# A change to a kernel

A Trainium2 kernel in raw Bass. Each change is traced through the code before it is run; then its result is given, and at the end why.

## The inputs

From the reference program:

~~~python
kernel_name = 'mk_recurrent_d2_jaxref_r8_05c400'
~~~

The reference program's inputs, by name, type and shape:

~~~text
L0_attn_X: float32 [4, 1024, 128]
L0_attn_W_qkv: float32 [128, 3072]
L0_attn_W_out: float32 [1024, 128]
L0_ffn_router_w: float32 [8, 128]
L0_ffn_w_fc: float32 [8, 512, 128]
L0_ffn_w_proj: float32 [8, 128, 512]
L0_ffn_shared_fc: float32 [512, 128]
L0_ffn_shared_proj: float32 [128, 512]
L1_attn_dt: float32 [64]
L1_attn_A: float32 [64]
L1_attn_Bmat: float32 [128, 64]
L1_attn_C: float32 [64, 128]
L1_attn_D: float32 [128]
L1_attn_norm_w: float32 [128]
L1_ffn_w_gate: float32 [352, 128]
L1_ffn_w_up: float32 [352, 128]
L1_ffn_w_down: float32 [128, 352]
~~~

## The kernel

This version passes the check below. Parts that the changes do not touch are left out, as marked.

~~~python
import concourse.bass as bass
from concourse import mybir
from contextlib import ExitStack
F32 = mybir.dt.float32
F32R = mybir.dt.float32r
BF16 = mybir.dt.bfloat16
U32 = mybir.dt.uint32
ALU = mybir.AluOpType
ACT = mybir.ActivationFunctionType
AX = mybir.AxisListType
B, T, D = 4, 1024, 128
NT = B * T
P = 128
TILES = NT // P
TPB = T // P
CH = 512
NCH = NT // CH
H, DH = 16, 64
PAIRS = H // 2
RING = 8
ADD0 = 8
E, FF = 8, 512
ROUTED = 2 * NT // CH + E - 1
ROW = D + 1
FT = FF // P
S = 64
INNER = 352
IB = [(0, 128), (128, 128), (256, 96)]
BLK = 16
LN_EPS = 1e-5
# ... lines 31 to 37 stand in the diff
    g.wv_hi = sb("wv_hi", [P, PAIRS, 2 * DH], F32R)
    g.wv_lo = sb("wv_lo", [P, PAIRS, 2 * DH], F32R)
    g.wo = [sb("wo0", [P, D], F32), g.wo_last]
    g.probs = sb("probs", [P, RING, 2, CH], F32)
    g.psum_k = [sb(f"psum_k{h}", [P, 2, CH], F32) for h in range(2)]
    g.mask = sb("mask", [P, 4], F32)
    g.place = sb("place", [P, 2, TILES], U32)
    g.ones = sb("ones", [P, DH], F32)
    g.ones_r = sb("ones_r", [P, P], F32R)
    g.mxw = sb("mxw", [P, 2, DH], F32)
    g.V = [sb(f"V{p}", [P, TPB, 2 * DH], F32) for p in range(2)]
    spare = g.psum_k[0][:, :, :].rearrange("p x c -> p (x c)")
    g.top_i = spare[:, 0:256].bitcast(U32).rearrange("p (t e) -> p t e", e=E)
    g.carry = spare[:, 256:512].rearrange("p (e t) -> p e t", e=E)
    g.before = spare[:, 512:640]
    g.ones_n = spare[:, 640:768]
    g.ratio = spare[:, 768:768 + TILES]
    g.iota8 = spare[:, 800:800 + E]
    g.tile_no = spare[:, 808:808 + ROUTED]
    g.row_no = spare[:, 840:841]
    g.attn_w_in = sem("attn_w_in")
    g.preset = sem("preset")
    g.w_staged = sem("w_staged")
# ... lines 61 to 68 stand in the diff
    stats = sb("ln_stats", [P, 2, TPB, 6], F32)
    mv = sb("ln_mean_var", [P, B, TPB, 2], F32)
    var_eps = sb("ln_var_eps", [P, B, TPB], F32)
    rstd = sb("ln_rstd", [P, B, TPB], F32)
    nbias = sb("ln_nbias", [P, B, TPB], F32)
    mhalf = sb("ln_mhalf", [P, TPB], F32)
    minus = sb("ln_minus", [P, TPB], F32)
    rw_raw = sb("rw_raw", [P, E], F32)
    rw = sb("rw", [P, 2, E], F32R)
    logits = sb("logits", [P, TILES, E], F32)
    top = sb("top", [P, TILES, 8], F32)
    gap = sb("gap", [P, TILES], F32)
    ps_t = [pb(f"ps_t{i}", [P, TPB * P]) for i in range(2)]
    ps_lg = [pb(f"ps_lg{i}", [P, TPB * 2 * E]) for i in range(2)]
    w_gu = sb("w_gu", [P, 6, D], F32)
# ... lines 84 to 117 left out
    with nc.Block() as block:
        @block.sync
        def _(sp):
            for b in range(B):
                sp.dma_start(x_tok[:, tiles(b), :], g.inp["X"][b].rearrange("(n p) d -> p n d", p=P)).then_inc(x_in[b], 16)
                if b == 0:
                    for dst, src in ((g.ident, "ident_d"), (rw_raw, "router_wT"), (g.iota8, "iota8_d"), (g.before, "before_d"),
                                     (g.tile_no, "tile_no_d"), (g.row_no, "row_no_d")):
                        sp.dma_start(dst[:, :], g.inp[src]).then_inc(consts_in, 16)
                    sp.dma_start(g.carry[:, :, :], g.inp["carry_d"]).then_inc(consts_in, 16)
            for k, src in enumerate((g.inp["w_gate_d"], g.inp["w_up_d"])):
                for j, (lo, n) in enumerate(IB):
                    sp.dma_start(w_gu[0:n, 3 * k + j, :], src[lo:lo + n, :]).then_inc(w1_in, 16)
            sp.dma_start(w_dn[:, :], g.inp["w_down_d"]).then_inc(w1_in, 16)
            sp.dma_start(g.qkv[:, :, :, :], g.inp["qkv_d"]).then_inc(g.attn_w_in, 16)
# ... lines 133 to 135 left out
            rows, blank_rows = (t.rearrange("(k p n) d -> k p (n d)", k=4, p=P) for t in (g.rows, g.inp["blank_d"]))
            for k in range(4):
                sp.dma_start(rows[k], blank_rows[k]).then_inc(blank, 16)
# ... lines 139 to 142 left out
        @block.gpsimd
        def _(pool):
            nc.gpsimd.memset(mhalf[:, :], -0.5).then_inc(mh_done, 1)
            nc.gpsimd.memset(minus[:, :], -1.0).then_inc(mh_done, 1)
            nc.gpsimd.memset(g.sT[:, :], 0.0).then_inc(g.preset, 1)
            nc.gpsimd.memset(g.ones_r[:, :].bitcast(F32), 1.0).then_inc(g.preset, 1)
            nc.gpsimd.memset(g.mxw[:, :, :], 0.0).then_inc(g.preset, 1)
            nc.gpsimd.memset(g.V[1][:, TPB - 2:TPB, :], 0.0).then_inc(g.preset, 1)
            nc.gpsimd.memset(g.ones[:, :], 1.0).then_inc(g.preset, 1)
            pool.wait_ge(mh_done, 2)
            for b in range(B):
                pool.wait_ge(var_done, b + 1)
                nc.gpsimd.tensor_tensor(rstd[:, b, :], var_eps[:, b, :], mhalf[:, :], ALU.pow).then_inc(rstd_done, 1)
                nc.gpsimd.tensor_tensor(nbias[:, b, :], mv[:, b, :, 0], minus[:, :], ALU.mult).then_inc(rstd_done, 1)
# ... lines 157 to 164 stand in the diff
            for k in range(2):
                val = W1[k].rearrange("p (n k) -> p n k", k=BLK)
                pool.wait_ge(w1_grid, k + 1)
                nc.gpsimd.tensor_tensor(val, val, w_s[k][:, :].unsqueeze(2).to_broadcast(val.shape), ALU.mult).then_inc(w1_done, 1)
        @block.scalar
        def _(act):
            def normalise(b):
                act.wait_ge(rstd_done, 3 * b + 3)
                for t in range(TPB):
                    x = x_tok[:, b * TPB + t, :]
                    ins = nc.scalar.activation(x, x, ACT.Identity, scale=rstd[:, b, t:t + 1], bias=nbias[:, b, t:t + 1])
                ins.then_inc(xn_done, 1)
            def high(b):
                act.wait_ge(xt_ready, b + 1)
                nc.scalar.activation(g.xh[:, cols(b)], ps_t[b % 2][:, :], ACT.Copy).then_inc(hi_done, 1)
            normalise(0)
            normalise(1)
            high(0)
            normalise(2)
            high(1)
            normalise(3)
            high(2)
# ... lines 187 to 194 stand in the diff
            high(3)
            act.wait_ge(w1_zero, 3)
            act.wait_ge(w1T_ready, 1)
            for k in range(2):
                nc.scalar.activation(wT[:, k * INNER:(k + 1) * INNER], ps_t[0][:, k * CH:k * CH + INNER], ACT.Copy)
            for j, (lo, n) in enumerate(IB):
                ins = nc.scalar.activation(wT[0:n, 2 * INNER + j * D:2 * INNER + (j + 1) * D], ps_t[1][0:n, j * P:(j + 1) * P], ACT.Copy)
            ins.then_inc(w1T_done, 1)
            act.wait_ge(gap_done, B)
            nc.scalar.activation(g.ratio[:, :], gap[:, :], ACT.Exp)
        @block.vector
        def _(v):
            n = 0
            def step(ins):
# ... lines 209 to 223 left out
            def low(b):
                v.wait_ge(hi_done, b + 1)
                nc.vector.tensor_tensor(g.xl[:, cols(b)], ps_t[b % 2][:, :], g.xh[:, cols(b)].bitcast(F32), ALU.subtract).then_inc(lo_done, 1)
            def two_largest(b):
# ... lines 228 to 235 left out
                nc.vector.tensor_tensor(gap[:, r], top[:, r, 1], top[:, r, 0], ALU.subtract).then_inc(gap_done, 1)
# ... lines 237 to 245 left out
            nc.vector.tensor_tensor(rw[:, 1, :], rw_raw[:, :], rw[:, 0, :].bitcast(F32), ALU.subtract).then_inc(rw_done, 1)
# ... lines 247 to 313 left out
def layer0_handed_on(nc, ctx, g):
    sb, pb, sem = g.scope(ctx)
    g.y_row = [sb(f"e_y_row{s}", [P, CH // P, D], F32) for s in range(4)]
    g.den, g.rden, g.raw, g.attn = [y[:, :, :].rearrange("p t d -> p (t d)") for y in g.y_row]
    x_raw = sb("e_x_raw", [P, 4 * (CH // P) * ROW], F32)
    g.x_raw = [x_raw[:, s * (CH // P) * ROW:(s + 1) * (CH // P) * ROW] for s in range(4)]
    g.V_next = x_raw[:, 0:TPB * 4 * DH].rearrange("p (t d) -> p t d", d=4 * DH)
# ... lines 321 to 324 left out
def load_rows(nc, sp, g, tile, s):
    dst = g.x_raw[s].rearrange("p (t d) -> p t d", d=ROW)
    sp.dma_start(dst, g.rows[bass.ds(tile * CH, CH), :].rearrange("(n p) d -> p n d", p=P)).then_inc(g.x_tile_in[s], 16)
def load_weights(nc, sp, g, first, w, s):
    sp.dma_start(w.bitcast(F32), g.w_split[bass.ds(first, P), :]).then_inc(g.w_tile_in[s], 16)
def layer1_early(nc, ctx, g):
    sb, pb, sem = g.scope(ctx)
# ... lines 332 to 385 left out
        ins = nc.vector.tensor_tensor(x, x, g.x_rest[b - 2], ALU.add)
# ... lines 387 to 389 left out
        ins = nc.vector.bn_stats(g.stats[:, b % 2, t, :], g.x1[:, b * TPB + t, :])
# ... lines 391 to 393 left out
        ins = nc.vector.bn_aggr(g.mv[:, b % 2, t, :], g.stats[:, b % 2, t, :])
# ... lines 395 to 420 left out
        ins = nc.scalar.activation(normalised(g, i)[:, 0, :], g.x1[:, i, :], ACT.Identity, scale=g.rstd[:, b % 2, t:t + 1],
                                   bias=g.nbias[:, b % 2, t:t + 1])
    ins.then_inc(g.xn_done, 1)
def expert_tiles(nc, ctx, g):
    sb, pb, sem = g.scope(ctx)
    NS = 4
    NTI = ROUTED + NCH
# ... lines 428 to 506 left out
    def tail(lag, n):
        last = NTI * n // NS
        return [divmod(k, n) for k in range(last - lag, last)]
# ... lines 510 to 519 left out
    with nc.Block() as block:
        @block.sync
        def _(sp):
            def rows(i, s):
# ... lines 524 to 527 left out
            def weights(i, s):
                first = sp.value_load(g.tile_w[0:1, bass.ds(at(i, s), 1)], min_val=0, max_val=(E - 1) * P)
                if not (isinstance(i, int) and i == 0):
                    sp.wait_ge(down_done, NH + (at(i, s) - NS + 1) * FT)
                load_weights(nc, sp, g, first, w[s][:, :], s)
# ... lines 533 to 541 left out
            for s in range(2, NS):
                rows(0, s)
# ... lines 544 to 548 left out
            with sp.Fori(*LOOP) as i:
                for s in range(NS):
                    rows(i, s)
                    weights(i, s)
            for u in range(LOOP[1] * NS, ROUTED):
                rows(*divmod(u, NS))
# ... lines 555 to 565 left out
        def _(pe):
# ... lines 567 to 617 left out
            def last_output():
                pe.wait_ge(last_attn, 1)
                for x in range(2):
                    rows = slice(x * DH, (x + 1) * DH)
                    ins = nc.tensor.matmul(ps_y[rows, :], g.wo_last[:, rows], g.attn, start=True, stop=True)
# ... lines 623 to 650 left out
            rows = tail(3, NS)
            token_rows(*rows.pop(0))
            for n, (i, q) in enumerate(tail(LAG, NB)):
# ... lines 654 to 657 left out
                if q % FT == 0:
                    token_rows(*rows.pop(0))
            token_rows(*rows.pop(0))
        @block.scalar
        def _(act):
            def tokens(i, s):
                act.wait_ge(xt_ready, at(i, s) + 1)
                nc.scalar.activation(x_hi[s % NX][:, :], ps_x[:, :], ACT.Copy).then_inc(xhi_done, 1)
# ... lines 666 to 669 left out
            def high(i, q):
                act.wait_ge(sq_done, NZ + i * NB + q + 1)
                act.wait_ge(down_done, i * NB + q + 1)
                nc.scalar.activation(h_hi[:, q % NH, :], r2[:, q % NH, :], ACT.Copy).then_inc(hi_done, 1)
            def result(i, s):
                act.wait_ge(down_done, NH + (at(i, s) + 1) * FT)
                act.wait_ge(y_ready, at(i, s) + 1)
                nc.scalar.activation(oT[s % NO][:, :], ps_o[s % NO][:, :], ACT.Copy).then_inc(o_done, 1)
            def token_rows(i, s):
# ... lines 679 to 681 left out
                nc.scalar.activation(y_row[s][:, :, :].rearrange("p t d -> p (t d)"), ps_y[:, :], ACT.Copy).then_inc(y_done, 1)
# ... lines 683 to 686 left out
            def shared_high():
                act.wait_ge(ws_in, 16)
                nc.scalar.activation(ws[:, 0:2 * FF], ws_raw[:, :], ACT.Copy).then_inc(wshi_done, 1)
# ... lines 690 to 729 left out
        def _(pool):
            def store(i, s):
# ... lines 732 to 734 left out
                for t in range(CH // P):
                    nc.gpsimd.indirect_dma_start(g.results[:, :], bass.IndirectOffsetOnAxis(ap=y_at[s][:, t, 0:1], axis=0),
# ... lines 737 to 760 left out
        def _(v):
            def tokens(i, s):
                v.wait_ge(xhi_done, at(i, s) + 1)
                nc.vector.tensor_tensor(x_lo[s % NX][:, :], ps_x[:, :], x_hi[s % NX][:, :].bitcast(F32), ALU.subtract).then_inc(xlo_done, 1)
# ... lines 765 to 773 left out
            def low(i, q):
                v.wait_ge(hi_done, i * NB + q + 1)
                nc.vector.tensor_tensor(h_lo[:, q % NH, :], r2[:, q % NH, :], h_hi[:, q % NH, :].bitcast(F32), ALU.subtract).then_inc(lo_done, 1)
# ... lines 777 to 791 left out
            def shared_low():
                v.wait_ge(wshi_done, 1)
                nc.vector.tensor_tensor(ws[:, 2 * FF:4 * FF], ws_raw[:, :], ws[:, 0:2 * FF].bitcast(F32), ALU.subtract).then_inc(wslo_done, 1)
# ... lines 795 to 822 left out
            def last_inverse(part):
                cols = slice(part * P, (part + 1) * P)
                nc.vector.reciprocal(g.rden[:, cols], g.den[:, cols]).then_inc(last_rden, 1)
# ... lines 826 to 837 left out
            last = tail(3, NS)
            weighted(*last[0])
# ... lines 840 to 842 left out
            weighted(*last[1])
# ... lines 844 to 846 left out
            weighted(*last[2])
            gated(NCH - 2)
            gated(NCH - 1)
def layer0_attention(nc, ctx, g):
    sb, pb, sem = g.scope(ctx)
    N = B * PAIRS
    KT = T // P
    STEPS = 2 * KT
    VISITS = STEPS // 2
    SCALE = DH ** -0.5
    QW = 2 * FF * E // N
    QUARTERS = 2 * FF // QW
    EARLY = 3
    PARTS = 4
    ADDS = KT - 1
    P0 = 2
    PRESETS = 5
    LATE_PRESETS = 7
    HEADS = [slice(x * DH, (x + 1) * DH) for x in range(2)]
    qkv, wout, w_hi, w_lo, wv_hi, wv_lo, wo = g.qkv, g.wout, g.w_hi, g.w_lo, g.wv_hi, g.wv_lo, g.wo
    probs, psum_k, mask, ones, ones_r, mxw, V = g.probs, g.psum_k, g.mask, g.ones, g.ones_r, g.mxw, g.V
    w_in, preset, w_staged, wlo_staged, add_done = g.attn_w_in, g.preset, g.w_staged, g.wlo_staged, g.add_done
# ... lines 869 to 874 stand in the diff
    den, rden, raw, attn = g.den, g.rden, g.raw, g.attn
    mxh = sb("mxh", [P, 2, 4, 2], F32)
    warm = sb("warm", [P, 1], F32)
    x_rows = sb("x_rows", [P, 2, ROW], F32)
    we = sb("we_raw", [P, QW], F32)
    we_hi = sb("we_hi", [P, QW], F32R)
    we_lo = sb("we_lo", [P, QW], F32R)
    at_rows = sb("at_rows", [P, 2, 1], U32)
    count = sb("count", [P, E], U32)
    starts = sb("starts", [P, E], F32)
    ring = [probs[:, k, :, :].rearrange("p x c -> p (x c)") for k in (1, 2)]
    spare = iter([ring[0][:, k * 256:(k + 1) * 256] for k in range(4)] +
                 [ring[1][:, a:b] for a, b in ((0, 256), (256, 512), (512, 512 + ROUTED * E), (768, 832), (832, 896),
                                                           (896, 896 + ROUTED), (928, 960), (960, 968), (968, 976))])
    pick = [next(spare).rearrange("p (t e) -> p t e", e=E) for k in range(2)]
    picks = next(spare).rearrange("p (t e) -> p t e", e=E)
    in_tile = next(spare).rearrange("p (e t) -> p e t", e=E)
    base = next(spare).rearrange("p (e t) -> p e t", e=E)
    row = next(spare).rearrange("p (t e) -> p t e", e=E)
    past = next(spare).rearrange("p (t e) -> p t e", e=E)
    pos_f = next(spare).rearrange("p (k t) -> p k t", k=2)
    top_f = next(spare).rearrange("p (t k) -> p t k", k=2)
    owner = next(spare)
    total = next(spare)
    fills = next(spare)
    ends = next(spare)
    ones_n = g.ones_n
    ps_s = [pb(f"ps_s{i}", [P, 2, CH]) for i in range(2)]
    ps_m = pb("ps_m", [P, 2, CH])
# ... lines 904 to 909 stand in the diff
    m_ready = sem("m_ready")
    m_done = sem("m_done")
    mx_done = sem("mx_done")
    shift_done = sem("shift_done")
    x_ready = sem("x_ready")
    hi_done = sem("qk_hi_done")
    xa_done = sem("xa_done")
    xv_done = sem("xv_done")
    rden_done = sem("rden_done")
    picked = sem("picked")
    scattered = sem("scattered")
    attn_done = sem("attn_done")
    xs_in = sem("xs_in")
    we_in = sem("we_in")
# ... lines 924 to 934 left out
    VISIT = [("out0", "K0"), ("den1", "Q0"), ("max1", "V0"), ("K1",), ("out1",), ("den0", "Q1"), ("max0", "V1"), ()]
    LATE = ("K1", "out1")
    LIST = [name for names in VISIT for name in names]
    FIRST = ["K0", "Q0", "K1", "Q1", "V0", "V1", "V2", "max0", "V3"]
    ps_n = [ps_s[1][:, k, 0:TILES * E] for k in range(2)]
# ... lines 940 to 943 left out
    READ = {"a": xa_done, "v": xv_done}
# ... lines 945 to 952 left out
    def max_bank(unit, i):
        k = unit * KT + i if isinstance(unit, int) else KT + EARLY
        return ps_s[0] if k < KT + EARLY and k % 2 else ps_m
# ... lines 956 to 966 left out
    def added(t):
        hf, kt = divmod(t, KT)
        return hf * ADDS + max(kt, 1)
    def maximum(t):
        unit, i = divmod(t + KT + EARLY, KT)
# ... lines 972 to 974 left out
    def pairs(eng):
        with eng.Fori(0, N // 2) as i:
            for par in range(2):
                yield i * 2 + par, par
    with nc.Block() as block:
        @block.sync
        def _(sp):
            def move(p):
                sp.dma_start(V[p][:, :, :], V_next[:, :, p * 2 * DH:(p + 1) * 2 * DH]).then_inc(v_moved[p], 16)
            def expert_part(n):
                rows, col = bass.ds(n // QUARTERS * P, P), n % QUARTERS * QW
                sp.wait_ge(we_lo_done, n + 1)
                sp.dma_start(g.w_split[rows, bass.ds(col, QW)], we_hi[:, :].bitcast(F32)).then_inc(we_out, 16)
                sp.dma_start(g.w_split[rows, bass.ds(col + 2 * FF, QW)], we_lo[:, :].bitcast(F32)).then_inc(we_out, 16)
            def load_part(n):
                sp.dma_start(we[:, :], g.inp["experts_d"][bass.ds(n // QUARTERS * P, P), bass.ds(n % QUARTERS * QW, QW)]).then_inc(we_in, 16)
# ... lines 991 to 993 left out
            with sp.Fori(0, N // 2) as i:
# ... lines 995 to 997 left out
                batch = bass.ds((n + 2) // PAIRS % B * T, T)
# ... lines 999 to 1012 left out
            sp.wait_ge(m_ready, KT + EARLY + N * STEPS)
            sp.wait_ge(xv_done, reads(N - 1, "Q1"))
            first = [sp.value_load(g.tile_w[0:1, s:s + 1], min_val=0, max_val=(E - 1) * P) for s in range(2)]
            load_weights(nc, sp, g, first[0], g.w_first[0][:, :], 0)
            load_rows(nc, sp, g, 1, 1)
            load_weights(nc, sp, g, first[1], g.w_first[1][:, :], 1)
        @block.tensor
        def _(pe):
# ... lines 1021 to 1031 left out
            def projection(n, name, b):
                bank_free(n, name)
                if name == "K0":
                    pe.wait_ge(w_staged, 1 if n is None else n + 2)
                    pe.wait_ge(wlo_staged, 1 if n is None else n + 2)
                c = "QKV".index(name[0])
                tok = bass.ds(b * T + int(name[1]) * CH, CH)
                out = bank(n, name)[:, :]
                nc.tensor.matmul(out, w_hi[:, c, :], g.xh[:, tok], start=True, stop=False)
                nc.tensor.matmul(out, w_hi[:, c, :], g.xl[:, tok], start=False, stop=False)
                nc.tensor.matmul(out, w_lo[:, c, :], g.xh[:, tok], start=False, stop=True).then_inc(x_ready, 1)
            def v_rows(n, name, par):
                bank_free(n, name)
                two = int(name[1]) + (par * 2 if n is not None else 0)
                if n is None:
                    hi, lo, w = g.xh, g.xl, slice(0, 2)
                else:
                    hi, lo, w = xs_hi, xs_lo, bass.ds((n // 2 + 1) % (PAIRS // 2) * 2, 2)
                    if two == 0:
                        pe.wait_ge(xs_in, n // 2 * 32 + 32)
                for t in range(2):
                    tok = slice((two * 2 + t) * P, (two * 2 + t + 1) * P)
                    out = bank(n, name)[:, t * 4 * DH:(t + 1) * 4 * DH]
                    nc.tensor.matmul(out, hi[:, tok], wv_hi[:, w, :].rearrange("p a d -> p (a d)"), start=True, stop=False)
                    nc.tensor.matmul(out, hi[:, tok], wv_lo[:, w, :].rearrange("p a d -> p (a d)"), start=False, stop=False)
                    ins = nc.tensor.matmul(out, lo[:, tok], wv_hi[:, w, :].rearrange("p a d -> p (a d)"), start=False, stop=True)
                ins.then_inc(x_ready, 1)
            def max_rows(n, name):
                bank_free(n, name)
                pe.wait_ge(mx_done, 1 if n is None else n * 2 + (2 if name == "max1" else 3))
                for x, rows in enumerate(HEADS):
                    ins = nc.tensor.matmul(bank(n, name)[rows, 0:P], mxw[:, x, :], g.ident[:, :], start=True, stop=True)
                ins.then_inc(x_ready, 1)
            def denominators(n, name):
                hf = int(name[3])
                bank_free(n, name)
                pe.wait_ge(add_done, ADD0 + n * 2 * ADDS + (0 if hf else ADDS))
                for x, rows in enumerate(HEADS):
                    ins = nc.tensor.matmul(ps_x[rows, :], ones[:, :], psum_k[hf][:, x, :], start=True, stop=True)
                ins.then_inc(x_ready, 1)
            def out_projection(n, name, par):
                hf = int(name[3])
                bank_free(n, name)
                pe.wait_ge(attn_done, n * 2 + (2 if hf else 1))
                for rows in HEADS:
                    ins = nc.tensor.matmul(ps_x[rows, :], wo[1 - par][:, rows], attn[:, :], start=True, stop=True)
                ins.then_inc(x_ready, 1)
            def row_max(unit, i, par, hf):
                kh, t = divmod(i, 4)
                m = max_bank(unit, i)
                if m is ps_s[0] or isinstance(unit, int):
                    if unit * KT + i >= 2:
                        pe.wait_ge(m_done, unit * KT + i - 1)
                else:
                    pe.wait_ge(m_done, unit * KT + i)
                q = hf * CH + t * P
                for x, rows in enumerate(HEADS):
                    ins = nc.tensor.matmul(m[:, x, :], q_hi[par][rows, q:q + P], k_hi[par][rows, kh * CH:(kh + 1) * CH],
                                           start=True, stop=True)
                ins.then_inc(m_ready, 1)
            def scores(n, par, t):
                hf, kt = divmod(t, KT)
# ... lines 1094 to 1109 stand in the diff
                    pe.wait_ge(p_done, P0 + n * STEPS + t + 1)
                for x, rows in enumerate(HEADS):
                    ins = nc.tensor.matmul(ps_v[rows, :], V[par][:, kt, rows], probs[:, t % RING, x, :],
                                           start=kt == 0, stop=kt == KT - 1)
                if kt == KT - 1:
                    ins.then_inc(v_ready, 1)
            def item(n, par, name, b):
                if name[0] == "V":
                    v_rows(n, name, par)
                elif name[:3] == "max":
                    max_rows(n, name)
                elif name[:3] == "den":
                    denominators(n, name)
                elif name[:3] == "out":
                    out_projection(n, name, par)
                else:
                    projection(n, name, b)
            def first(*names):
# ... lines 1128 to 1133 left out
            first("K0", "Q0")
# ... lines 1135 to 1138 left out
            for k, left in enumerate((g.before, ones_n)):
                nc.tensor.matmul(ps_n[k], left[:, :], picks[:, :, :].rearrange("p t e -> p (t e)"), start=True, stop=True).then_inc(n_ready, 1)
            first_max(0, 1)
            first("K1")
            first_max(0, 2, 3)
            first("Q1")
            pe.wait_ge(hi_done, rounded(None, "K1"))
            first_max(0, 4, 5, 6, 7)
            first("V0", "V1", "V2", "max0")
            pe.wait_ge(hi_done, rounded(None, "Q1"))
            first_max(1, *range(EARLY))
            first("V3")
            pe.wait_ge(preset, LATE_PRESETS)
            pe.wait_ge(xv_done, AHEAD["v"])
# ... lines 1153 to 1158 stand in the diff
                    p = t // 2
                    unit, i = maximum(t)
                    other = 1 - par if unit > 1 else par
                    if t == KT - EARLY:
                        pe.wait_ge(hi_done, rounded(n, "Q0"))
                    if t == KT - EARLY + KT // 2:
                        pe.wait_ge(hi_done, rounded(n, "K1"))
                    if t == STEPS - EARLY:
                        pe.wait_ge(hi_done, rounded(n, "Q1"))
                    if t % 2 == 0:
                        row_max(n * 2 + unit, i, other, unit % 2)
                        scores(n, par, t)
# ... lines 1171 to 1176 stand in the diff
                    if p == 0:
                        values(n - 1, 1 - par, STEPS - 2, True)
                        values(n - 1, 1 - par, STEPS - 1, True)
                    else:
                        if p == 1:
                            pe.wait_ge(raw_done, n * 2 + 1)
                            pe.wait_ge(v_moved[par], n // 2 * 16 + 16)
                        if p == VISITS // 2 + 1:
                            pe.wait_ge(raw_done, n * 2 + 2)
                        values(n, par, t - 3, False)
                        values(n, par, t - 2, False)
                    for name in VISIT[p]:
                        if name in LATE or name != VISIT[p][0]:
                            item(n, par, name, b)
            item(N, 0, LAST[0], 0)
            values(N - 1, 1, STEPS - 2, False)
            values(N - 1, 1, STEPS - 1, False)
            for name in LAST[1:]:
                item(N, 0, name, 0)
        @block.scalar
# ... lines 1197 to 1204 stand in the diff
                    return
                act.wait_ge(x_ready, nth(n, name))
                if name[0] in "KQ":
                    nc.scalar.activation((k_hi if name[0] == "K" else q_hi)[par][:, chunk(name)], bank(n, name)[:, :], ACT.Copy).then_inc(hi_done, 1)
                elif name[0] == "V":
                    two = int(name[1]) + (0 if n is None else 2 - 2 * par)
                    rows = V_next[:, two * 2:two * 2 + 2, :].rearrange("p t d -> p (t d)")
                    if n is not None and two == 0:
                        act.wait_ge(v_moved[1], n // 2 * 16 + 16)
                    nc.scalar.activation(rows, bank(n, name)[:, :], ACT.Copy).then_inc(xa_done, 1)
                else:
                    nc.scalar.activation(den[:, :], ps_x[:, :], ACT.Copy).then_inc(xa_done, 1)
            def expert_part(n):
                act.wait_ge(we_in, n * 16 + 16)
                if not (isinstance(n, int) and n == 0):
                    act.wait_ge(we_out, n * 32)
                nc.scalar.activation(we_hi[:, :], we[:, :], ACT.Copy).then_inc(we_hi_done, 1)
            def keep_values(k):
                act.wait_ge(v_ready, k)
                nc.scalar.activation(raw[:, :], ps_v[:, :], ACT.Copy).then_inc(raw_done, 1)
            act.wait_ge(preset, PRESETS)
            nc.scalar.activation(warm[:, :], ones[:, 0:1], ACT.Exp)
            act.sem_inc(p_done, P0)
# ... lines 1228 to 1236 stand in the diff
                    act.wait_ge(s_ready, n * STEPS + t + 1)
                    if t >= RING:
                        act.wait_ge(add_done, ADD0 + n * 2 * ADDS + added(t - RING))
                    else:
                        act.wait_ge(add_done, ADD0 + n * 2 * ADDS + added(t + STEPS - RING) - 2 * ADDS)
# ... lines 1242 to 1249 stand in the diff
                        act.wait_ge(attn_done, n * 2 + 2)
                        keep_values(n * 2 + 2)
                    for name in VISIT[p][1:]:
                        read(n, name, 1 - par)
                    if p == VISITS // 2:
                        expert_part(n)
                    if p == VISITS - 1:
                        stage(n, par)
            keep_values(N * 2 + 1)
            read(N, "den1", 0)
        @block.gpsimd
        def _(pool):
            nc.gpsimd.memset(ones_n[:, :], 1.0).then_inc(ones_n_done, 1)
            nc.gpsimd.memset(probs[:, 0, :, :], 0.0).then_inc(preset, 1)
            nc.gpsimd.memset(probs[:, RING - 2:RING, :, :], 0.0).then_inc(preset, 1)
# ... lines 1265 to 1271 stand in the diff
                nc.gpsimd.tensor_copy(at_rows[:, :, :], g.pos[:, :, bass.ds(n, 1)]).then_inc(picked, 1)
            def scatter(k):
                nc.gpsimd.indirect_dma_start(g.rows[:, :], bass.IndirectOffsetOnAxis(ap=at_rows[:, k, 0:1], axis=0),
                                             x_rows[:, k, :], None).then_inc(scattered, 16)
            pool.wait_ge(pos_done, 1)
            take(0)
            pool.wait_ge(routed, 2)
            for n, par in pairs(pool):
                for t in range(STEPS):
                    hf, kt = divmod(t, KT)
                    if t == 1:
                        pool.wait_ge(picked, n * 3 + 3)
                    if kt == 1:
                        pool.wait_ge(x_ready, nth(n, "den1") if hf else nth(n, "den0") - len(LIST))
                    if kt:
                        pool.wait_ge(p_done, P0 + n * STEPS + t + 1)
                        if kt > 1:
                            pool.wait_ge(add_done, ADD0 + n * 2 * ADDS + hf * ADDS + kt - 1)
                        acc = psum_k[hf][:, :, :]
                        nc.gpsimd.tensor_tensor(acc, probs[:, (t - 1) % RING, :, :] if kt == 1 else acc,
                                                probs[:, t % RING, :, :], ALU.add).then_inc(add_done, 1)
# ... lines 1293 to 1299 stand in the diff
        @block.vector
        def _(v):
            def row_max(unit, i):
                kh, t = divmod(i, 4)
                v.wait_ge(m_ready, unit * KT + i + 1)
                if i == 0 and not (isinstance(unit, int) and unit == 0):
                    v.wait_ge(mx_done, unit)
                nc.vector.tensor_reduce(mxh[:, kh, t, :], max_bank(unit, i)[:, :, :], AX.X, ALU.max).then_inc(m_done, 1)
                if i == KT - 1:
                    v.wait_ge(m_done, unit * KT + KT)
                    nc.vector.tensor_reduce(mxw[:, :, 0:4], mxh[:, :, :, :].rearrange("p k t x -> p x t k"), AX.X, ALU.max).then_inc(mx_done, 1)
            def low(n, name, par):
                hi, lo = (k_hi, k_lo) if name[0] == "K" else (q_hi, q_lo)
                v.wait_ge(hi_done, rounded(n, name))
                nc.vector.tensor_tensor(lo[par][:, chunk(name)], bank(n, name)[:, :], hi[par][:, chunk(name)].bitcast(F32), ALU.subtract).then_inc(xv_done, 1)
            def shifts(n, name):
                hf = int(name[3])
                v.wait_ge(x_ready, nth(n, name))
                nc.vector.tensor_tensor(shift[hf][:, :].rearrange("p (j q) -> p j q", j=4),
                                        bank(n, name)[:, 0:P].unsqueeze(1).to_broadcast([P, 4, P]),
                                        mask[:, :].unsqueeze(2).to_broadcast([P, 4, P]), ALU.mult).then_inc(shift_done, 1)
                v.wait_ge(shift_done, 1 if n is None else n * 2 + (2 if hf else 3))
                v.sem_inc(xv_done, 1)
            def inverse(n, hf, part):
                cols = slice(part * P, (part + 1) * P)
                v.wait_ge(xa_done, reads(n, f"den{hf}"))
                ins = nc.vector.reciprocal(rden[:, cols], den[:, cols])
                if part == PARTS - 1:
                    ins.then_inc(rden_done, 1)
            def expert_part(n):
                v.wait_ge(we_hi_done, n + 1)
                nc.vector.tensor_tensor(we_lo[:, :], we[:, :], we_hi[:, :].bitcast(F32), ALU.subtract).then_inc(we_lo_done, 1)
            def normalise(n, hf):
                k = n * 2 + (1 if hf else 2)
# ... lines 1334 to 1336 left out
            def add_out(n, name):
                pair = (n + N - 1) % N
                v.wait_ge(x_ready, nth(n, name))
                tok = bass.ds(pair // PAIRS * T + int(name[3]) * CH, CH)
# ... lines 1341 to 1355 left out
            def tiles_of_experts():
# ... lines 1357 to 1365 left out
                step(nc.vector.tensor_tensor(starts[:, :], ends[:, :], fills[:, :], ALU.subtract))
            def first_rows():
                step(nc.vector.scalar_tensor_tensor(base[:, :, :], starts[:, :].unsqueeze(2).to_broadcast([P, E, TILES]), float(CH),
                                                    base[:, :, :], ALU.mult, ALU.add))
                step(nc.vector.tensor_tensor(base[:, :, :], base[:, :, :], in_tile[:, :, :], ALU.subtract))
# ... lines 1371 to 1413 left out
            first_max(1, *range(EARLY))
            shares()
            for n, par in pairs(v):
                nxt = 1 - par
# ... lines 1418 to 1481 left out
def layer1(nc, ctx, g):
    sb, pb, sem = g.scope(ctx)
# ... lines 1484 to 1559 left out
    def rows(b):
# ... lines 1561 to 1566 left out
    def first(c):
        return c == 0
    def last(c):
# ... lines 1570 to 1589 left out
    with nc.Block() as block:
        @block.sync
        def _(sp):
            def inputs(b):
                sp.dma_start(g.x_rest[b - 2].rearrange("p (n d) -> p n d", d=D), g.inp["X"][b].rearrange("(n p) d -> p n d", p=P)).then_inc(g.x_in[b], 16)
            for dst, src in ((bmat, g.inp["Bmat_d"]), (cmat, g.inp["C_d"]), (drow, g.inp["D_d"]), (nw, g.inp["norm_w_d"])):
                sp.dma_start(dst[:, :], src).then_inc(c_in, 16)
# ... lines 1597 to 1609 left out
        def _(pool):
            def scaled(out, q, n):
                s, _, val, m = q
                nb = val.shape[1]
                nc.gpsimd.tensor_tensor(val[:, :, :], val[:, :, :], m[:, :, :], ALU.subtract).then_inc(grid_done, 1)
                pool.wait_ge(grid_done, n + 1)
                return nc.gpsimd.tensor_tensor(out, val[:, :, :], s[:, :].unsqueeze(2).to_broadcast([P, nb, BLK]), ALU.mult)
            def quantised_input(c, end, n, q=q_x):
                pool.wait_ge(q_step, end)
                if not first(c):
# ... lines 1620 to 1640 left out
            def body(c):
                n = streams_before(c)
                if not first(c):
                    pool.wait_ge(hT_ready, c)
                for i, end in enumerate((A_END,) if last(c) else (A_END, 2 * QL if no_input(c) else B_END)):
# ... lines 1646 to 1655 left out
        def _(act):
            def rms_rows(b):
                act.wait_ge(xn_done, b + 1)
                act.wait_ge(rstd_step, RS * b + RS)
                for t in range(TPB):
                    ins = nc.scalar.activation(u[:, t, :], normalised(g, b * TPB + t)[:, 0, :], ACT.Copy, scale=rrms[:, b % 2, t:t + 1])
                ins.then_inc(u_done, 1)
            def normed_T(b):
                act.wait_ge(uT_ready, b + 1)
                nc.scalar.activation(uT[:, :], ps_d[:, :], ACT.Copy, scale=nw[:, 0:1]).then_inc(uT_done, 1)
            def state_inputs(b):
                act.wait_ge(up_ready, b + 1)
                r = slice(b % 2 * S, (b % 2 + 1) * S)
                nc.scalar.activation(ud[r, b // 2, :], ps_d[r, :], ACT.Copy, scale=g.dts[r, 0:1]).then_inc(ud_done, 1)
            def input_T(c):
                act.wait_ge(xT_ready, c + 1)
                nc.scalar.activation(xqT[:, :], ps_x, ACT.Copy).then_inc(xqT_done, 1)
            def gates(c, half):
                for t in range(half * HT, (half + 1) * HT):
                    act.wait_ge(gu_ready, c * TC + t + 1)
                    if not first(c) or t >= 2:
# ... lines 1677 to 1681 left out
            def hidden_T(c):
                act.wait_ge(hT_ready, c + 1)
                for j, (lo, n) in enumerate(IB):
                    ins = nc.scalar.activation(hqT[0:n, j, :], ps_h[j][0:n, :], ACT.Copy)
                ins.then_inc(hT_done, 1)
            def gate(c):
                act.wait_ge(dn_ready, c + 1)
                if not first(c):
                    act.wait_ge(pr2_done, c)
                nc.scalar.activation(g1[:, :], ps_x, ACT.Silu).then_inc(g1_done, 1)
            def recurrence(c):
                act.wait_ge(y_ready, c + 1)
                nc.scalar.activation(g.sT[:, c * CH:(c + 1) * CH], ps_h[c % 2], ACT.Copy).then_inc(y_done, 1)
            def last_hidden_T(k):
                cols = slice(k * HC, (k + 1) * HC)
                act.wait_ge(hT_ready, LAST + 1 + k)
                for j, (lo, n) in enumerate(IB):
                    ins = nc.scalar.activation(hqT[0:n, j, cols], ps_h[j][0:n, cols], ACT.Copy)
# ... lines 1700 to 1718 left out
            def body(c):
# ... lines 1720 to 1733 left out
                if not last(c):
# ... lines 1735 to 1739 left out
                if not first(c):
# ... lines 1741 to 1745 left out
                if first(c):
# ... lines 1747 to 1754 left out
                if last(c):
                    gate(c - 1)
                if last(c) or not recurrences_last(c):
# ... lines 1758 to 1765 left out
        def _(v):
# ... lines 1767 to 1773 left out
            def hidden(c, t):
                v.wait_ge(sg_done, c * TC + t + 1)
                nc.vector.tensor_tensor(h[:, bass.ds(c % 2, 1), t, :].rearrange("p a i -> p (a i)"),
# ... lines 1777 to 1795 left out
            def scaled_half(q):
                s, _, val, m = q
                nb = val.shape[1]
                step(nc.vector.tensor_tensor(val[:, :, :], val[:, :, :], m[:, :, :], ALU.subtract))
                nc.vector.tensor_tensor(hq[:, HT:TC, :].rearrange("p t (n k) -> p (t n) k", k=BLK), val[:, :, :],
                                        s[:, :].unsqueeze(2).to_broadcast([P, nb, BLK]), ALU.mult).then_inc(hq_last_done, 1)
            def halves(c):
                return ((h[:, bass.ds(c % 2, 1), i * HT:(i + 1) * HT, :].rearrange("p a t (n k) -> p (a t n) k", k=BLK),
                         *(a[:] for a in q_h[i])) for i in range(2))
            def body(c):
# ... lines 1806 to 1813 left out
                if first(c):
# ... lines 1815 to 1818 left out
                if not last(c):
                    hidden(c + 1, 0)
                step_A(1, 1)
                if not last(c):
# ... lines 1823 to 1830 left out
                if not last(c):
# ... lines 1832 to 1836 left out
                if not first(c):
# ... lines 1838 to 1841 left out
                for j, k in enumerate((0, 1, 2, 3, 5, 6)):
# ... lines 1843 to 1848 left out
                    if k == 0 and not last(c):
# ... lines 1850 to 1854 left out
            def gated(c):
                v.wait_ge(y_done, c + 1)
                v.wait_ge(g1_done, c + 1)
                if not first(c):
                    v.wait_ge(o_done, c)
                nc.vector.tensor_tensor(pr2[:, :], g.sT[:, bass.ds(c * CH, CH)], g1[:, :], ALU.mult).then_inc(pr2_done, 1)
# ... lines 1861 to 1878 left out
        def _(pe):
# ... lines 1880 to 1898 left out
            def gate_up(c, half):
                pe.wait_ge(xqT_done, c + 1)
                for t in range(half * HT, (half + 1) * HT):
                    if not first(c) or t >= 2:
# ... lines 1903 to 1941 left out
            def body(c):
                if not last(c):
# ... lines 1944 to 1946 left out
                if not first(c):
# ... lines 1948 to 1957 left out
                if first(c):
# ... lines 1959 to 2011 left out
        def sb(name, shape, dt):
            return ctx.enter_context(nc.sbuf_tensor(name, shape, dt))
        def pb(name, shape):
            return ctx.enter_context(nc.psum_tensor(name, shape, F32))
        def sem(name):
            return ctx.enter_context(nc.semaphore(name))
        return sb, pb, sem
def program(nc, args, out):
# ... lines 2020 to 2022 left out
    g.rows = nc.dram_tensor("rows", (ROUTED * CH, ROW), F32, kind="Internal").ap()
# ... lines 2024 to 2027 left out
        sb, pb, sem = g.scope(ctx)
# ... lines 2029 to 2053 left out
def layouts(np, a):
# ... lines 2055 to 2060 left out
    wq = a["L0_attn_W_qkv"].reshape(D, PAIRS, 2 * DH, 3)
    carry = np.ones((P, E, TILES), np.float32)
    carry[:, :, 0] = 0.0
    blank = np.zeros((ROUTED * CH, ROW), np.uint32)
    blank[:, D] = 2 * NT + np.arange(ROUTED * CH)
    mask = np.zeros((2, DH, 4), np.float32)
    for j in range(4):
        mask[:, j, j] = -1.0
    return {
        "X": c(a["L0_attn_X"]),
        "ident_d": np.eye(P, dtype=np.float32),
        "iota8_d": c(np.broadcast_to(np.arange(E, dtype=np.float32), (P, E))),
        "router_wT": c(a["L0_ffn_router_w"].T),
        "before_d": np.triu(np.ones((P, P), np.float32), 1),
        "carry_d": carry,
        "tile_no_d": c(np.broadcast_to(np.arange(ROUTED, dtype=np.float32), (P, ROUTED))),
# ... lines 2077 to 2083 stand in the diff
        "blank_d": blank.view(np.float32),
        "dt_d": c(np.tile(a["L1_attn_dt"], 2).reshape(P, 1)),
        "A_d": c(np.tile(a["L1_attn_A"], 2).reshape(P, 1)),
        "Bmat_d": c(a["L1_attn_Bmat"]),
        "C_d": c(np.concatenate([a["L1_attn_C"]] * 2)),
        "D_d": c(np.tile(a["L1_attn_D"], CH // P).reshape(1, CH)),
        "norm_w_d": c(a["L1_attn_norm_w"].reshape(D, 1)),
        "w_gate_d": c(a["L1_ffn_w_gate"]),
        "w_up_d": c(a["L1_ffn_w_up"]),
        "w_down_d": c(a["L1_ffn_w_down"]),
    }
def kernel(**inputs):
    import numpy as np
    import concourse.bacc as bacc
    from concourse.bass_utils import run_bass_kernel_spmd as run
# ... lines 2099 to 2107 left out
~~~

## The check

Each version is built for the chip and then run in the instruction-level simulator with its race detector on. The run must end, and the outputs must be finite and agree with the reference within bounds. A version can fail by a data race, a semaphore race, a deadlock, NaN or inf, wrong values, a read of memory that it has not written, or a refusal by the build. The simulator fills memory that was never written with NaN and refuses most reads of bytes that still belong to an earlier tile. The race detector takes semaphore waits and drains, with what follows from them, as order. Queue order serves between TensorE's matmuls and transposes, except in the row-tile case below; on another engine it does not order a compute instruction's write after an earlier compute instruction's read, whatever the distance. It also counts as data races, when nothing orders them, two engines on one PSUM bank and 32-partition quadrant, reads included; two matmuls from different row tiles of one tiling mode into one bank and quadrant; and two Pool instructions in which different Q7 cores both read or both write the same 16 partitions, the cores being counted from each operand's start partition. A wait on an engine's compute instruction covers its earlier compute instructions. Most reads of SBUF or PSUM bytes last written under another tensor's name are refused, padding included.

## Change 1, to the kernel above

~~~diff
--- before.py
+++ after.py
@@ -31,7 +31,7 @@
 RMS_EPS = 1e-6
 def attention_early(nc, ctx, g):
     sb, pb, sem = g.scope(ctx)
-    g.qkv = sb("qkv_raw", [P, PAIRS, 3, 2 * DH], F32)
+    g.qkv = sb("qkv_raw", [P, 3, PAIRS, 2 * DH], F32)
     g.wout = sb("wout_raw", [P, PAIRS, D], F32)
     g.w_hi = sb("w_hi", [P, 2, 2 * DH], F32R)
     g.w_lo = sb("w_lo", [P, 2, 2 * DH], F32R)
@@ -61,8 +61,7 @@
     g.wlo_staged = sem("wlo_staged")
     g.add_done = sem("add_done")
 def rest_of_w_qkv(nc, g, src):
-    nc.gpsimd.tensor_tensor(g.w_lo[:, :, :].rearrange("p c d -> p (c d)"), src,
-                            g.w_hi[:, :, :].rearrange("p c d -> p (c d)").bitcast(F32), ALU.subtract).then_inc(g.wlo_staged, 1)
+    nc.gpsimd.tensor_tensor(g.w_lo[:, :, :], src, g.w_hi[:, :, :].bitcast(F32), ALU.subtract).then_inc(g.wlo_staged, 1)
 def layer0_norm_and_router(nc, ctx, g):
     sb, pb, sem = g.scope(ctx)
     x_tok = g.x_tok[:, :].rearrange("p (n d) -> p n d", d=D)
@@ -157,8 +156,8 @@
                 pool.wait_ge(rstd_done, 3 * b + 2)
                 nc.gpsimd.tensor_tensor(nbias[:, b, :], nbias[:, b, :], rstd[:, b, :], ALU.mult).then_inc(rstd_done, 1)
             pool.wait_ge(g.w_staged, 1)
-            nc.gpsimd.tensor_tensor(g.wv_lo[:, :, :], g.qkv[:, :, 2, :], g.wv_hi[:, :, :].bitcast(F32), ALU.subtract)
-            rest_of_w_qkv(nc, g, g.qkv[:, 0, 0:2, :].rearrange("p c d -> p (c d)"))
+            nc.gpsimd.tensor_tensor(g.wv_lo[:, :, :], g.qkv[:, 2, :, :], g.wv_hi[:, :, :].bitcast(F32), ALU.subtract)
+            rest_of_w_qkv(nc, g, g.qkv[:, 0:2, 0, :])
             for k in range(2):
                 pool.wait_ge(w1_step, 11 + k)
                 nc.gpsimd.tensor_tensor(W1[k], W1[k], w_m[k][:, :], ALU.subtract).then_inc(w1_grid, 1)
@@ -187,8 +186,8 @@
             act.wait_ge(g.attn_w_in, 64)
             nc.scalar.activation(g.wo[0][:, :], g.wout[:, 0, :], ACT.Copy)
             nc.scalar.activation(g.wo[1][:, :], g.wout[:, 1, :], ACT.Copy)
-            nc.scalar.activation(g.wv_hi[:, :, :], g.qkv[:, :, 2, :], ACT.Copy)
-            nc.scalar.activation(g.w_hi[:, :, :], g.qkv[:, 0, 0:2, :], ACT.Copy).then_inc(g.w_staged, 1)
+            nc.scalar.activation(g.wv_hi[:, :, :], g.qkv[:, 2, :, :], ACT.Copy)
+            nc.scalar.activation(g.w_hi[:, :, :], g.qkv[:, 0:2, 0, :], ACT.Copy).then_inc(g.w_staged, 1)
             for k in range(2):
                 act.wait_ge(w1_step, 7 + k)
                 nc.scalar.activation(w_m[k][:, :], W1[k], ACT.Abs).then_inc(w1_size, 1)
@@ -869,6 +868,7 @@
     even = [w[:, k * T:(k + 1) * T] for w in g.w_first for k in range(2)]
     k_hi, k_lo, q_hi, q_lo = ([even[k], sb(f"{name}1", [P, T], F32R)] for k, name in enumerate(("k_hi", "k_lo", "q_hi", "q_lo")))
     shift = [sb(f"shift{h}", [P, CH], F32R) for h in range(2)]
+    shift_all = qkv[:, 2, :, :].rearrange("p a d -> p (a d)").rearrange("p (x c) -> p x c", c=CH)
     V_next = g.V_next
     xs_hi = sb("xs_hi", [P, T], F32R)
     xs_lo = sb("xs_lo", [P, T], F32R)
@@ -904,6 +904,8 @@
     ps_v = pb("ps_v", [P, CH])
     ps_x = pb("ps_x", [P, CH])
     s_ready = sem("s_ready")
+    spread_ready = sem("spread_ready")
+    seeded = sem("seeded")
     p_done = sem("p_done")
     v_ready = sem("v_ready")
     raw_done = sem("raw_done")
@@ -1094,16 +1096,17 @@
                 keys, qs = slice(kt * P, (kt + 1) * P), slice(hf * CH, (hf + 1) * CH)
                 if t == 0:
                     pe.wait_ge(xv_done, n * PER["v"] + AHEAD["v"] - 1)
-                if kt == 0:
-                    pe.wait_ge(shift_done, n * 2 + hf + 1)
-                pe.wait_ge(p_done, P0 + n * STEPS + t - 1)
+                pe.wait_ge(seeded, n * STEPS + t + 1)
                 o = ps_s[t % 2]
-                for lhs, rhs, first, last in ((k_hi, q_hi, True, False), (k_lo, q_hi, False, False), (k_hi, q_lo, False, False)):
+                for lhs, rhs in ((k_hi, q_hi), (k_lo, q_hi), (k_hi, q_lo)):
                     for x, rows in enumerate(HEADS):
-                        nc.tensor.matmul(o[:, x, :], lhs[par][rows, keys], rhs[par][rows, qs], start=first, stop=last)
+                        ins = nc.tensor.matmul(o[:, x, :], lhs[par][rows, keys], rhs[par][rows, qs], start=False, stop=True,
+                                               skip_group_check=True)
+                ins.then_inc(s_ready, 1)
+            def spread(hf, k):
                 for x, rows in enumerate(HEADS):
-                    ins = nc.tensor.matmul(o[:, x, :], ones_r[rows, :], shift[hf][rows, :], start=False, stop=True)
-                ins.then_inc(s_ready, 1)
+                    ins = nc.tensor.matmul(ps_s[k][:, x, :], ones_r[rows, :], shift[hf][rows, :], start=True, stop=True)
+                return ins
             def values(n, par, t, seen):
                 hf, kt = divmod(t, KT)
                 if not seen:
@@ -1153,6 +1156,10 @@
             pe.wait_ge(n_read, 1)
             for x, rows in enumerate(HEADS):
                 nc.tensor.matmul(ps_v[rows, :], ones[:, :], probs[:, 0, x, :], start=True, stop=False)
+            pe.wait_ge(shift_done, 1)
+            pe.wait_ge(m_done, KT + EARLY - 1)
+            spread(0, 1)
+            spread(0, 0).then_inc(spread_ready, 1)
             for n, par in pairs(pe):
                 b = (n + 1) // PAIRS % B
                 for t in range(STEPS):
@@ -1171,6 +1178,10 @@
                         continue
                     scores(n, par, t)
                     row_max(n * 2 + unit, i, other, unit % 2)
+                    if t % KT == KT - 1:
+                        pe.wait_ge(shift_done, n * 2 + t // KT + 2)
+                        pe.wait_ge(p_done, P0 + n * STEPS + t)
+                        spread(1 - t // KT, 0).then_inc(spread_ready, 1)
                     for name in VISIT[p][:1]:
                         if name not in LATE:
                             item(n, par, name, b)
@@ -1197,8 +1208,7 @@
         def _(act):
             def stage(n, par):
                 nc.scalar.activation(wo[1 - par][:, :], wout[:, bass.ds((n + 1) % PAIRS, 1), :].rearrange("p a d -> p (a d)"), ACT.Copy)
-                nc.scalar.activation(w_hi[:, :, :].rearrange("p c d -> p (c d)"),
-                                     qkv[:, bass.ds((n + 2) % PAIRS, 1), 0:2, :].rearrange("p a c d -> p (a c d)"),
+                nc.scalar.activation(w_hi[:, :, :], qkv[:, 0:2, bass.ds((n + 2) % PAIRS, 1), :].rearrange("p c a d -> p c (a d)"),
                                      ACT.Copy).then_inc(w_staged, 1)
             def read(n, name, par):
                 if name[:3] in ("max", "out"):
@@ -1228,9 +1238,17 @@
             for name in FIRST:
                 read(None, name, 0)
                 if name == "V2":
-                    nc.scalar.activation(w_hi[:, :, :], qkv[:, 1, 0:2, :], ACT.Copy).then_inc(w_staged, 1)
+                    nc.scalar.activation(w_hi[:, :, :], qkv[:, 0:2, 1, :], ACT.Copy).then_inc(w_staged, 1)
+            def keep_shift(k):
+                act.wait_ge(spread_ready, k)
+                nc.scalar.activation(shift_all[:, :, :], ps_s[0][:, :, :], ACT.Copy).then_inc(seeded, 1)
+            def seed(k, t):
+                act.wait_ge(p_done, k)
+                nc.scalar.activation(ps_s[t % 2][:, :, :], shift_all[:, :, :], ACT.Copy).then_inc(seeded, 1)
             act.wait_ge(preset, LATE_PRESETS)
             act.wait_ge(routed, 2)
+            keep_shift(1)
+            seed(P0, 1)
             for n, par in pairs(act):
                 for t in range(STEPS):
                     p = t // 2
@@ -1242,8 +1260,17 @@
                     nc.scalar.activation(probs[:, t % RING, :, :], ps_s[t % 2][:, :, :], ACT.Exp, scale=SCALE).then_inc(p_done, 1)
                     if t % 2 == 0:
                         continue
+                    for name in VISIT[p]:
+                        if name[:3] == "den":
+                            read(n, name, 1 - par)
+                    if t % KT == KT - 1:
+                        keep_shift(n * 2 + t // KT + 2)
+                    else:
+                        seed(P0 + n * STEPS + t, t + 1)
+                    seed(P0 + n * STEPS + t + 1, t + 2)
                     for name in VISIT[p][:1]:
-                        read(n, name, 1 - par)
+                        if name[:3] != "den":
+                            read(n, name, 1 - par)
                     if p == 0:
                         keep_values(n * 2 + 1)
                     if p == VISITS // 2:
@@ -1265,7 +1292,7 @@
             nc.gpsimd.memset(psum_k[1][:, :, :], 1.0).then_inc(add_done, 1)
             pool.sem_inc(add_done, ADD0 - 1)
             pool.wait_ge(w_staged, 2)
-            rest_of_w_qkv(nc, g, qkv[:, 1, 0:2, :].rearrange("p c d -> p (c d)"))
+            rest_of_w_qkv(nc, g, qkv[:, 0:2, 1, :])
             def take(n):
                 nc.gpsimd.tensor_copy(x_rows[:, :, 0:D], g.x_tok[:, bass.ds(n * D, D)].unsqueeze(1).to_broadcast([P, 2, D])).then_inc(picked, 1)
                 nc.gpsimd.tensor_copy(x_rows[:, :, D:ROW].bitcast(U32), g.place[:, :, bass.ds(n, 1)]).then_inc(picked, 1)
@@ -1293,7 +1320,7 @@
                     if kt == 1:
                         scatter(hf)
                 pool.wait_ge(w_staged, n + 3)
-                rest_of_w_qkv(nc, g, qkv[:, bass.ds((n + 2) % PAIRS, 1), 0:2, :].rearrange("p a c d -> p (a c d)"))
+                rest_of_w_qkv(nc, g, qkv[:, 0:2, bass.ds((n + 2) % PAIRS, 1), :].rearrange("p c a d -> p c (a d)"))
                 pool.wait_ge(scattered, (n + 1) * 2 * 16)
                 take((n + 1) % TILES)
             pool.wait_ge(scattered, 2 * TILES * 16)
@@ -2077,7 +2104,7 @@
         "row_no_d": np.arange(P, dtype=np.float32).reshape(P, 1),
         "experts_d": both(a["L0_ffn_w_fc"], a["L0_ffn_w_proj"]),
         "shared_d": both(a["L0_ffn_shared_fc"][None], a["L0_ffn_shared_proj"][None]),
-        "qkv_d": c(wq.transpose(0, 1, 3, 2)),
+        "qkv_d": c(wq.transpose(0, 3, 1, 2)),
         "wout_d": c(a["L0_attn_W_out"].reshape(PAIRS, P, D).transpose(1, 0, 2)),
         "mask_d": c(mask.reshape(P, 4)),
         "place_d": c(np.arange(2 * NT, dtype=np.uint32).reshape(2, TILES, P).transpose(2, 0, 1)),
~~~

### Trace

1. Hunks in order.
   - `g.qkv` becomes [P, 3, PAIRS, 128], same bytes.
   - `rest_of_w_qkv` takes 3-D operands.
   - The early `wv_lo`, `w_lo`, `wv_hi` and `w_hi` reads are re-indexed.
   - `shift_all`, a view of `qkv[:, 2]`, is added.
   - Semaphores `spread_ready` and `seeded` are added.
   - `scores` loses its shift matmuls and its waits on `shift_done` and `p_done`; it waits on `seeded` and uses `start=False`.
   - `spread` writes `ps_s[k]`. There is a prologue pair, then one at t=7 and one at t=15.
   - `stage` and the second `w_hi` load are re-indexed.
   - ACT gains `keep_shift` and `seed`, run before the loop and on odd t. The den reads move ahead of them.
   - Two Pool slices and the `qkv_d` transpose change.

2. Layout. `wq` is (D, PAIRS, 128, 3), and `transpose(0, 3, 1, 2)` gives (D, 3, PAIRS, 128), which matches the tile. `qkv[:, 0:2, 0, :]` is [P, 2, 128], equal to `w_hi`. The dynamic slice has a=1, so `p c (a d)` is also [P, 2, 128]. The shapes agree.

3. `shift_all`. `qkv[:, 2, :, :]` is 8*128 = 1024 contiguous floats, viewed as [P, 2, 512]. Does anyone still need the raw V weights? Their printed readers are ACT's `wv_hi` and Pool's `wv_lo` in the earlier function. The attention code slices only `0:2`. The name is still `qkv_raw`, so no stale name is involved.

4. Written bits. Is a seed added to or overwritten? `spread` with `start=True` writes all 512 columns of both banks of `ps_s[k]` over 128 output partitions. That sets every bit in `ps_s[1]` and then `ps_s[0]`. ScalarE writes leave the bits alone, as the Trainium skill's PSUM page says, so three `start=False` matmuls add onto the seed. `ps_s[1]` gets no later `start=True` write in the printed loop, so its bits stay set. The values are right: `ones_r` rows sum the masked shift for every key, and the result does not depend on kt.

5. Row tiles. x=0 reads rows 0-63 and writes bank `[:, 0, :]`; x=1 reads rows 64-127 and writes bank `[:, 1, :]`. The banks differ, for `spread` and `scores` alike.

6. Prologue banks. `spread(0, 1)` overwrites the `ps_n` area after `pe.wait_ge(n_read, 1)`. `spread(0, 0)` overwrites `ps_s[0]`, which row maxima used for k = 1, 3, 5, 7, 9. `m_done >= KT + EARLY - 1` = 10 means k=0..9 have been read, so k=9 is covered. k=10 is in `ps_m`.

7. Counts of `seeded`. The prologue gives 1 (t=0) and 2 (t=1). After t=1 it is 4, serving t=2 and 3. After t=7 it is 10, serving t=8 and 9. After t=15 it is 18, and n=1 needs 17 and 18. `scores` asks for n*16+t+1, so every count matches.
   `spread_ready`: the prologue gives 1, n=0 t=7 gives 2 against `keep_shift(2)`, and t=15 gives 3 against `keep_shift(3)`. These match too.

8. Reuse of `ps_s`. `seed(P0 + n*16 + t, t + 1)` waits for Exp t-1, the last reader of that parity. `seed(P0 + n*16 + t + 1, t + 2)` waits for Exp t. The spread at t=7 waits `p_done` P0+n*16+7, which is Exp 6 on `ps_s[0]`. ACT then reads after `spread_ready`, and PE's next scores wait for `seeded`. No PSUM conflict shows.

9. `shift[hf]`. The spread of `shift[1]` at t=7 waits `shift_done` n*2+2, given by max1 issued at p=2. The spread of `shift[0]` at t=15 waits n*2+3, given by max0 at p=6. The next overwrite by DVE waits on `x_ready` of a later matmul, which covers the spread's reads.

10. Deadlock? At t=7 ACT stands in `keep_shift` after Exp 7. PE needs only Exp 6, `shift_done` and the row maximum, and it issues the spread before the late K1 item. The den reads at p=1 and p=5 wait for items PE issues in the same visit, needing adds of exponentials already given. DVE's loop order is left out; the printed lines show no cycle.

11. `shift_all` on ACT. `keep_shift(1)` runs `activation(shift_all[:, :, :], ps_s[0][:, :, :], ACT.Copy).then_inc(seeded, 1)`. The next instruction, in `seed(P0, 1)`, is `act.wait_ge(p_done, k)` with k = 2, then a Copy that reads `shift_all`. What orders that read after the write? `p_done` got its 2 from `act.sem_inc(p_done, P0)`, before the FIRST reads, so the wait passes at once and says nothing about `keep_shift`. No ACT line waits on `seeded`.

12. Does ACT's queue order suffice? The Trainium skill's vector engine page reports that consecutive same-engine read-after-write is not safe without a semaphore, a ScalarE accumulator output read by the next op included, and that the compiler treats this dependency as needing one. The check counts waits and drains as order and gives queue order only to TensorE. Neither a wait nor a drain stands here. Elsewhere this kernel puts a wait between such pairs: `v.wait_ge(m_done, unit * KT + KT)` before reading `mxh`, and `pool.wait_ge(grid_done, n + 1)` before reading `val`.

13. The same in the loop. At n=0, t=7: Exp 7 raises `p_done` to 10, `keep_shift(2)` writes `shift_all`, and `seed(10, 9)` waits for 10, which Exp 7 gave before the write. Unordered again, and likewise at t=15. At t=9 `seed` waits for Exp 8, which came after `keep_shift`, so a middle trip is ordered.

14. The reverse direction: `keep_shift` at t=7 overwrites what the seed for t=7 read. It waits for the spread, issued after PE's `seeded >= 8`, which that seed gave. This closes.

15. Weighing. Layout, bits, counts, bank reuse and progress all hold on the printed lines. The unordered write and read of `shift_all` on ScalarE occurs on every schedule, first in the prologue before the pair loop. The detector is expected to report it there as a data race on SBUF.

Verdict before the run: it fails with a data race (chance of passing: 8 in 100).

### Result

The version failed with a data race.

~~~text
RaceCondition: Single-core race (core 0)
READ(qkv_raw) without proper synchronization with prior op WRITE(qkv_raw) which is Activation instruction #59, but this READ is only synchronized with Activation instructions through #56.
Prior Instruction I-1708 : ACT Activation wait:S[spread_ready]>=1 out=[dt.float32@qkv_raw_set+2048:[[3072, 128], [1, 1024]]] in=[dt.float32@ps_s0_set:[[1024, 128], [1, 1024]], 0, 1, 0] func=ActivationFunctionType.Copy  update:S[seeded]++1
Current Instruction I-1710 : ACT Activation wait:S[p_done]>=2 out=[dt.float32@ps_s1_set:[[1024, 128], [1, 1024]]] in=[dt.float32@qkv_raw_set+2048:[[3072, 128], [1, 1024]], 0, 1, 0] func=ActivationFunctionType.Copy  update:S[seeded]++1
~~~

## Trying a fix

Steps 11 to 13 found this fault. WRITE #59 is I-1708, the Copy in `keep_shift(1)`; READ I-1710 is the Copy in `seed(P0, 1)`, whose `p_done` >= 2 reaches only #56. The repair makes ScalarE wait for that write's `seeded` increment, at the loop's two calls also.

~~~diff
--- before.py
+++ after.py
@@ -1243,4 +1243,5 @@
                 act.wait_ge(spread_ready, k)
                 nc.scalar.activation(shift_all[:, :, :], ps_s[0][:, :, :], ACT.Copy).then_inc(seeded, 1)
+                act.wait_ge(seeded, (k - 1) * KT + 1)
             def seed(k, t):
                 act.wait_ge(p_done, k)
~~~

The calls `keep_shift(1)`, `(2)` and `(3)` raise `seeded` to 1, 9 and 17, which is `(k - 1) * KT + 1`, so every later seed follows the write of `shift_all`. The waited increment belongs to the instruction just issued, so no new cycle arises. The first race may have hidden another in the loop or in left-out lines; the printed waits on bank reuse, `shift` and the reverse direction hold, so a pass is likely. Chance of passing: 85 in 100.

The patched version passed the check.

The pass confirms the wait on `seeded`, and the check reports no second fault; the patched version was not run on a chip. The patch cures the fault and keeps the whole change. It gives up only the overlap of `seed` with `keep_shift`. One reading is wrong: "whose `p_done` >= 2 reaches only #56". `act.sem_inc(p_done, P0)` precedes the `FIRST` reads, so order up to #56 comes from other waits.

## Why change 1 failed

The deciding rule is the check's: outside TensorE only waits and drains order a read after a write. Before the change no printed ScalarE line read `shift`: TensorE did, behind `shift_done`.

For a chip, the Trainium skill's vector engine page says that the compiler treats a same-engine read-after-write as needing a semaphore, and it reports stale reads, with no semaphore between consecutive instructions, of a just-written tail and of an accumulator output. Here the reader starts at the first of the 1024 columns that the writer has just written, and neither run here shows whether a chip would return stale values.

The trace in hindsight. The forecasts of failure and then of a pass were right. Steps 11 and 12 decided the first. Recounted: `seeded` stands at 2 after the prologue, 10 after t=7 and 18 after t=15; Exp 7 brings `p_done` to 10; `m_done` 10 covers k=9.

Step 10 rests partly on the left-out DVE loop. The failing run stopped at the prologue pair, but the patched version differs only by the wait inside `keep_shift`. Its pass settles for the simulator the doubts on layout, written bits, bank reuse, `shift` overwrite and progress in steps 2 to 10 and 14. The loop instances in step 13 were not reported by the failing run; the wait in the helper covers them too, and no run tested them without it.

To carry over. When a change adds a buffer that one instruction writes and a later one on the same engine, other than TensorE, reads, check that a wait or drain orders the read after the write. The wait may name the writer's own increment or that of a later compute instruction on the same engine, as that of Exp 8 does in step 13; a wait already met by work before the write orders nothing between them.
